# A change to a kernel

A Trainium2 kernel in raw Bass. Each change is traced through the code before it is run; then its result is given, and at the end why.

## The inputs

From the reference program:

~~~python
kernel_name = 'mk_gnn_ffn_d2_gnn_r32_cc86c4'
~~~

The reference program's inputs, by name, type and shape:

~~~text
x: float32 [256, 512]
src: int32 [4352]
dst: int32 [4352]
edge_attr_512: float32 [4352, 512]
L0_gnn_W: float32 [512, 512]
L0_gnn_b: float32 [512]
L0_gnn_diffusion_weights: float32 [4]
L0_ffn_Wr: float32 [512, 4]
L0_ffn_br: float32 [4]
L0_ffn_Wgate: float32 [4, 512, 4]
L0_ffn_bgate: float32 [4, 4]
L0_ffn_W1: float32 [16, 512, 64]
L0_ffn_W3: float32 [16, 512, 64]
L0_ffn_W2: float32 [16, 64, 512]
L1_gnn_path_coeffs: float32 [64]
L1_gnn_path_indices: int32 [64, 3]
L1_ffn_controller: float32 [512, 16, 4]
L1_ffn_f1: float32 [512, 16, 4, 32]
L1_ffn_f2: float32 [16, 4, 32, 512]
~~~

## The kernel

This version passes the check below. Parts that the changes do not touch are left out, as marked.

~~~python
import concourse.bass as bass
from concourse import mybir
from contextlib import ExitStack
def graph_and_experts(nc, x, src, dst, edge, gnn_w, gnn_b, diff_w, wr, br, wgate, bgate,
                      w1, w3, w2, coef, paths, ctrl, f1, f2, out):
    F32, BF16, I32 = mybir.dt.float32, mybir.dt.bfloat16, mybir.dt.int32
    ALU, ACT, AX = mybir.AluOpType, mybir.ActivationFunctionType, mybir.AxisListType
    P = 128
    N, D = x.shape
    H = N // P
    KC = D // P
    E = src.shape[0]
    T = E // P
    NP = coef.shape[0]
    U = 32
    NS = D // U
    G = wr.shape[1]
    EX = wgate.shape[1]
    HC = w2.shape[0] // P
    STEPS = diff_w.shape[0] - 1
    TG = 16
    NG = N // TG
    ES = ctrl.shape[1]
    FC = f2.shape[0] // P
    EQ = ES // FC
    FE = P // EQ
    PH = P // TG
    ROWQ = 4
    RQ = P // ROWQ
    EQX = EX // ROWQ
    QF = FC // EQ
    GR = 32 // TG
    NR = P // 32
    BLOCKS = [10, 14, 10]
    FIRST = [0, 10, 24]
    KEPT = [8, 6, 4]
    PT = 4
    PE_TILES = BLOCKS[0]
    PT2 = [k - PT for k in KEPT]
    ROW_PATHS = -(-NP // 3)
    COL_PATHS = -(-NP // 6)
    assert NS ** 6 <= 2 ** 24
    LEAD, REST_LEAD = 6, 11
    NB = len(BLOCKS)
    QT = -(-PE_TILES // 4)
    BMAX = max(BLOCKS)
    LATE = FIRST[2]
    SLOTS = 12
    OWN_SLOTS, XN_SLOTS, PART_SLOTS = 5, 2, 3
    DR = 5
    BEHIND = 14
    DIRECT = [0, 8, 0]
    SPLIT = 8
    KEPT_AT = BLOCKS[2] - KEPT[2] - (BLOCKS[2] - SPLIT)
    OH_A, OH_B = 7, 9
    STEP_W = N + 2
    assert sum(BLOCKS) == T and STEPS == 3
    with ExitStack() as ctx:
        def sb(name, shape, dt=F32):
            return ctx.enter_context(nc.sbuf_tensor(name, shape, dt))
        def sem(name):
            return ctx.enter_context(nc.semaphore(name))
        psum = ctx.enter_context(nc.psum_tensor("psum", [P, 8 * 512], F32))
        bank = [psum[:, i * 512:(i + 1) * 512] for i in range(8)]
        def path_sums(k):
            return psum[:, 4 * 512:].rearrange("p (s e) -> p s e", e=PT * U)[:, bass.ds(k, 1), :].rearrange("p o e -> p (o e)")
        def more_sums(b, k):
            n = PT2[b] * U
            return psum[:, 0:NS * n].rearrange("p (s e) -> p s e", e=n)[:, bass.ds(k, 1), :].rearrange("p o e -> p (o e)")
        xs = sb("xs", [P, H, D])
        xn = sb("xn", [P, H, D])
        edges = sb("edges", [P, T, D])
        src_t = sb("src_t", [P, H, PE_TILES * P], BF16)
        xn_rows = nc.dram_tensor("xn_rows", [N, D], F32, kind="Internal").ap()
# ... lines 75 to 94 left out
        def extra_slots(room, n):
            return room[:, 0:n * BMAX * U].rearrange("p (s t u) -> p s t u", s=n, u=U)
# ... lines 97 to 101 left out
        def slot(n):
            return slots[n % SLOTS]
        def direct(b, p):
            return p < DIRECT[b]
        def carve(base, dt_size=4):
# ... lines 107 to 124 left out
        take = carve(big[:, :])
        w_sb = take([KC, D])
        w1_sb = take([KC, w1.shape[1]])
        w3_sb = take([KC, w3.shape[1]])
        w2_sb = take([HC, D])
        src_oh = take([T, N], BF16)
# ... lines 131 to 144 left out
        take = carve(late)
        xnT = take([KC, N])
        bias_b = take([D])
        eye = take([H, N])
        adj = take([H, N])
        cur = take([H, D])
        cmat = take([H, N])
        link_b = take([H, N], BF16)
# ... lines 153 to 156 left out
        series, series2 = (xparts[:, k].rearrange("p h d -> p (h d)").bitcast(F32).rearrange("p (h n) -> p h n", h=H)
                           for k in range(2))
        src_bc = carve(small)([PE_TILES * P], BF16)
        rest = carve(small)([H, D])
        take = carve(late)
        take([KC, N])
        hT = take([HC, N])
        gate = [take([N]), take([N])]
# ... lines 165 to 168 left out
        dw_b = take([STEPS + 1])
        route_bias = take([G + EX])
        tw_sb = take([H * EX])
        w_cat = take([KC, G + EX])
        take = carve(edges[:, 0:LATE, :].rearrange("p t f -> p (t f)"))
        f1_sb = take([KC, f1.shape[1]])
        f2_lo = take([6, D])
        ctrl_sb = take([KC, ES])
        f2_hi = carve(late)([FC - 6, D])
        take = carve(big[:, :])
        set_of, row_sets, row_group = take([EQ]), take([P // EQ]), take([PH])
        group_of, pair_of = take([PH]), take([GR])
        set_wide, group_wide = take([P]), take([P])
        xnT2 = take([KC, N])
        logit = take([P])
        top = take([PH])
        permT = take([P])
        permT_b = take([P], BF16)
        perm_r = take([H, FC, GR, EQ])
        yT = take([KC, FC, NG * EQ])
        back = take([H, QF, P])
        hid_x = take([2, EQ, P])
        hid_bd = take([FC, NG * EQ])
        made_rows = take([QF, H, D])
        def load_words(engine, lo, n):
            regs = [engine.alloc_register(f"{engine.engine.name}_word{load_words.made + i}") for i in range(n)]
            load_words.made += n
            engine.load(regs, path_w[0:1, lo:lo + n])
            return [engine.snap(r, donate=True, min_val=0, max_val=NS ** 6 - 1) for r in regs]
        load_words.made = 0
        def moved(engine, value, top):
            reg = engine.alloc_register(f"{engine.engine.name}_moved{load_words.made}")
            load_words.made += 1
            engine.reg_mov(reg, value)
            return engine.snap(reg, donate=True, min_val=0, max_val=top)
        def move_word(engine, words, i):
            words[i] = moved(engine, words[i], NS ** 6 - 1)
        def column(word, field):
            v = word
            if field:
                v = v // NS ** field
            if field < 5:
                v = v % NS
            return nc.s_assert_within(v, 0, NS - 1,
                                      skip_runtime_bounds_check_because="segment numbers are below the segments")
        def segment(ap, seg):
            return ap.rearrange("p t (s u) -> p t s u", u=U)[:, :, bass.ds(seg, 1), :].rearrange("p t o u -> p t (o u)")
        def first_column(words, p):
            return column(words[p % ROW_PATHS], 2 * (p // ROW_PATHS))
        def out_column(words, p):
            return column(words[p % ROW_PATHS], 2 * (p // ROW_PATHS) + 1)
        def single_column(words, p):
            return column(words[p // 6], p % 6)
        def scatter_order(b):
            tiles = [FIRST[b] + i % BLOCKS[b] for i in range(KEPT[b], KEPT[b] + BLOCKS[b])]
            return [(FIRST[b] + i, t) for i, t in enumerate(tiles)]
        def tile_sums(b, t):
            i = t - FIRST[b]
            return kept_sums[b][:, i, :] if i < KEPT[b] else rest_sums[b][:, i - KEPT[b], :]
        def scatter_paths(b):
            n = BLOCKS[b - 1] if b else 0
            return [1 + i * (NP - 4) // n for i in range(n)]
        scatter_tile = {n: t for b in range(NB) for n, t in scatter_order(b)}
        split_tiles = [t for _, t in scatter_order(NB - 1)][BLOCKS[NB - 1] - SPLIT:]
        def gather_bank(t):
            return bank[(0, 1, 2, 4, 5, 6, 7, 3)[t % 8]]
        def copied_before(t):
            return (t + 1) // 2
        def sum_banks(b):
            return [4, 5, 6, 7] + list(range(PT2[b]))
        def banks_before(b):
            return sum(len(sum_banks(i)) for i in range(b))
        def rows_bank(q, h):
            return bank[(6, 7, 0, 1, 2, 3, 4, 5)[H * q + h]]
        def f2_sb(c):
            return f2_lo[:, c, :] if c < 6 else f2_hi[:, c - 6, :]
# ... lines 245 to 249 left out
        made = sem("made")
        const = sem("const")
        chain = sem("chain")
        var_ready, root_ready = sem("var_ready"), sem("root_ready")
# ... lines 254 to 256 left out
        shift_v, shift_a = sem("shift_v"), sem("shift_a")
        h_ps, h_ready = sem("h_ps"), sem("h_ready")
        bc_ps, bc_copied, src_made = sem("bc_ps"), sem("bc_copied"), sem("src_made")
        cnt_ps, link_ready, sym_ps, adj_ready = (sem(n) for n in ("cnt_ps", "link_ready", "sym_ps", "adj_ready"))
        cmat_ready, s2_ps, s3_ps, series_ready, series2_ready = (
            sem(n) for n in ("cmat_ready", "s2_ps", "s3_ps", "series_ready", "series2_ready"))
# ... lines 263 to 285 left out
        def by_vector(t):
            return t % 3 == 2
        def halves(ap):
            return ap.rearrange("(h p) f -> p h f", p=P)
        def rows(ap):
            return ap.rearrange("(c p) n -> p c n", p=P)
        edge_v = edge.rearrange("(p t) f -> p t f", p=P)
        @block.sync
        def _(sp):
# ... lines 295 to 297 left out
            sp.dma_start(w_sb, rows(gnn_w)).then_inc(w_in, 16)
            sp.dma_start(bias_b, gnn_b.rearrange("(o n) -> o n", o=1).broadcast_to([P, D])).then_inc(bias_in, 16)
            sp.dma_start(dw_b, diff_w.rearrange("(o n) -> o n", o=1).broadcast_to([P, STEPS + 1])).then_inc(bias_in, 16)
            sp.dma_start(route_bias[:, 0:G], br.rearrange("(o n) -> o n", o=1).broadcast_to([P, G])).then_inc(small_in, 16)
# ... lines 302 to 320 left out
            w = f1.shape[1] // 2
            for i in range(2 * KC):
                sp.wait_ge(mults, NP * (NB - 1) + 4 + 5 * i)
                sp.dma_start(f1_sb[:, i // 2, i % 2 * w:(i % 2 + 1) * w], rows(f1)[:, i // 2, i % 2 * w:(i % 2 + 1) * w])\
# ... lines 325 to 335 left out
        def _(pool):
            def eye_of(ap, base, made_at):
                pool.wait_ge(made, made_at)
                return nc.gpsimd.affine_select(out=ap, in_=ap, compare_op=ALU.not_equal, fill=1.0, base=base,
                                               pattern=[[-1, ap.shape[-1]]], channel_multiplier=1)
            nc.gpsimd.memset(ident[:], 0.0).then_inc(made, 1)
            nc.gpsimd.memset(ident_b, 0.0).then_inc(made, 1)
            nc.gpsimd.memset(eye, 0.0).then_inc(made, 1)
            nc.gpsimd.memset(zero_b[:], 0.0).then_inc(const, 1)
            nc.gpsimd.iota(iota_w[:], pattern=[[1, STEP_W]], base=0, channel_multiplier=0,
                           allow_small_or_imprecise_dtypes=True).then_inc(const, 1)
            nc.gpsimd.iota(node_id[:], pattern=[[P, H]], base=0, channel_multiplier=1,
                           allow_small_or_imprecise_dtypes=True).then_inc(const, 1)
            nc.gpsimd.memset(eps[:], 1e-5).then_inc(const, 1)
            eye_of(ident[:], 0, 1).then_inc(const, 1)
            eye_of(ident_b, 0, 2).then_inc(const, 1)
            for h in range(H):
                eye_of(eye[:, h, :], P * h, 3).then_inc(const, 1)
            pool.wait_ge(xn_ready, 2 * H)
            nc.gpsimd.memset(spread, 0.0).then_inc(made, 1)
# ... lines 356 to 360 left out
            def gather_rows(b):
                if b == 1:
                    pool.wait_ge(xn_out, 16 * H)
                else:
                    pool.wait_ge(mults, NP * (b - 1))
                for i in range(BLOCKS[b]):
                    nc.gpsimd.indirect_dma_start(
                        out=x1g[b % 2][:, i, :], out_offset=None, in_=xn_rows,
                        in_offset=bass.IndirectOffsetOnAxis(ap=idx_i[:, 0, FIRST[b] + i:FIRST[b] + i + 1], axis=0))\
                        .then_inc(row_in[b], 16)
# ... lines 371 to 385 left out
        def _(act):
            def root_of_variance(n, h):
                act.wait_ge(var_ready, H * n + h + 1)
                nc.scalar.activation(root[:, h:h + 1], mv[:, h, 1:2], ACT.Sqrt, bias=eps[:]).then_inc(root_ready, 1)
            def copy_xnT(stage, to):
                act.wait_ge(xnT_ps, 2 * stage + 1)
                nc.scalar.activation(to[:, 0:2, :].rearrange("p c n -> p (c n)"), bank[0], ACT.Copy)\
                    .then_inc(xnT_ready, 1)
            act.wait_ge(const, 4)
            def copy_broadcast(lo, hi):
                for q in range(lo, hi):
                    n = min(4, PE_TILES - 4 * q) * P
                    act.wait_ge(bc_ps, q + 1)
                    nc.scalar.activation(src_bc[:, q * 512:q * 512 + n], bank[6 + q % 2][:, 0:n], ACT.Copy)\
                        .then_inc(bc_copied, 1)
            nc.scalar.activation(root[:, H:H + 1], eps[:], ACT.Sqrt)
            scalar_tiles = [t for t in range(T) if not by_vector(t)]
            def make_steps(lo, hi):
                for t in scalar_tiles[lo:hi]:
                    nc.scalar.activation(steps[:, t, :], iota_w[:], ACT.Sign, bias=idx_f[:, 2, t:t + 1], scale=-1.0)\
                        .then_inc(steps_a, 1)
# ... lines 407 to 442 left out
            def copy_gathered(t):
                act.wait_ge(gat_ps, t + 1)
                nc.scalar.activation(x1g[0][:, t, :], gather_bank(t), ACT.Copy).then_inc(gathered, 1)
            def one_hot(n):
                if n >= DR:
                    act.wait_ge(scattered, n - DR + 1)
                nc.scalar.activation(dst_oh[:, n % DR, :], dst_ohb[:, scatter_tile[n], :], ACT.Copy).then_inc(dst_made, 1)
            def scattered_at(n):
                b = max(i for i in range(NB) if FIRST[i] <= n)
                return NP * (b + 1) + scatter_paths(b + 1)[n - FIRST[b]]
# ... lines 453 to 517 left out
            kept_banks = len(sum_banks(NB - 1))
            for i in range(SPLIT + 1):
                if i == KEPT_AT:
                    act.wait_ge(block_out, banks_before(NB))
                if i < SPLIT:
                    nc.scalar.activation(sum_parts[:, i, 0, :], tile_sums(NB - 1, split_tiles[i]), ACT.Copy).then_inc(hi_done, 1)
                if i:
                    act.wait_ge(left_done, i)
                    nc.scalar.activation(sum_parts[:, i - 1, 1, :], tile_sums(NB - 1, split_tiles[i - 1]), ACT.Copy)\
                        .then_inc(mid_done, 1)
                    if i < KEPT_AT:
                        copy_sums(NB - 1, (i - 1) * kept_banks // (KEPT_AT - 1), i * kept_banks // (KEPT_AT - 1))
            def keep_x3(h):
                act.wait_ge(xn_ready, 3 * H + h + 1)
                nc.scalar.activation(xs[:, h, :], bank[2 + h], ACT.Copy).then_inc(x3_ready, 1)
            for h in range(H):
                root_of_variance(3, h)
            keep_x3(0)
            copy_xnT(2, xnT2)
            keep_x3(1)
            for i in range(0, H * NR, 2):
                act.wait_ge(y_ps, i + 1)
                nc.scalar.activation(yT[:, :, :, 8 * i:8 * i + 8].rearrange("p k c n -> p (k c) n"),
                                     bank[i].rearrange("p (a n) -> p a n", n=GR * EQ), ACT.Copy).then_inc(y_even, 1)
            def keep_hidden(k):
                act.wait_ge(hidT_ps, k + 1)
                nc.scalar.activation(hid_bd[:, 8 * k:8 * k + 8, :].rearrange("p c n -> p (c n)"), bank[4 + k], ACT.Copy)\
                    .then_inc(bd_made, 1)
            keep_hidden(0)
            for q in range(QF):
                if q == 1:
                    keep_hidden(1)
                act.wait_ge(rows_ps, H * q + 1)
                nc.scalar.activation(made_rows[:, q, 0, :], rows_bank(q, 0), ACT.Copy).then_inc(rows_h0, 1)
        @block.vector
        def _(dve):
            links = [0]
            lns = [0]
            def link(ins):
                links[0] += 1
                ins.then_inc(chain, 1)
                dve.wait_ge(chain, links[0])
            def variance(h, of=xs[:]):
                link(nc.vector.bn_stats(out=stats[:, h, :], in_=of[:, h, :]))
                nc.vector.bn_aggr(out=mv[:, h, :], in_=stats[:, h, :]).then_inc(var_ready, 1)
            def normalise(h, of=xs[:]):
                lns[0] += 1
                dve.wait_ge(root_ready, lns[0])
                link(nc.vector.reciprocal(rstd[:, h:h + 1], root[:, h:h + 1]))
                nc.vector.tensor_scalar(xn[:, h, :], of[:, h, :], mv[:, h, 0:1], rstd[:, h:h + 1],
                                        ALU.subtract, ALU.mult).then_inc(xn_ready, 1)
            def copy_xnT(stage, to):
                dve.wait_ge(xnT_ps, 2 * stage + 2)
                nc.vector.tensor_copy(to[:, 2:4, :].rearrange("p c n -> p (c n)"), bank[1]).then_inc(xnT_ready, 1)
            def one_hots(lo, hi):
                for t in range(lo, hi):
                    nc.vector.tensor_scalar(src_oh[:, t, :], iota_b, idx_f[:, 0, t:t + 1], None, ALU.is_equal)\
                        .then_inc(onehot, 1)
                    if by_vector(t):
                        nc.vector.tensor_scalar(steps[:, t, :], iota_w[:], idx_f[:, 2, t:t + 1], None, ALU.is_le)\
                            .then_inc(steps_v, 1)
            def dst_one_hots(lo, hi):
                for t in range(lo, hi):
                    nc.vector.tensor_scalar(dst_ohb[:, t, :], iota_b, idx_f[:, 1, t:t + 1], None, ALU.is_equal)\
                        .then_inc(dst_hot, 1)
            dve.wait_ge(idx_in, 32)
            nc.vector.tensor_copy(src_b, idx_i[:, 0]).then_inc(idx_ready, 1)
            nc.vector.tensor_scalar(idx_f[:, 2], idx_i[:, 1], 0.5, None, ALU.add).then_inc(idx_ready, 1)
            nc.vector.tensor_copy(idx_f[:, 0:2], idx_i).then_inc(idx_ready, 1)
            dve.wait_ge(idx_ready, 3)
            dve.wait_ge(const, 3)
            one_hots(0, OH_A)
            dve.wait_ge(x_in, 16)
            for h in range(H):
                variance(h)
            one_hots(OH_A, OH_B)
            for h in range(H):
                normalise(h)
            one_hots(OH_B, T)
            dve.wait_ge(cnt_ps, 1)
            nc.vector.tensor_copy(shifted[:, 1, :], bank[5][:, 1:N + 1]).then_inc(shift_v, 1)
            for h in range(H):
                dve.wait_ge((shift_a, shift_v)[h], 1)
                nc.vector.tensor_tensor(link_b[:, h, :], bank[4 + h][:, 0:N], shifted[:, h, :], ALU.is_gt)\
                    .then_inc(link_ready, 1)
            def src_one_hots(lo, hi):
                for q in range(lo, hi):
                    n = min(4, PE_TILES - 4 * q) * P
                    dve.wait_ge(bc_copied, q + 1)
                    for h in range(H):
                        nc.vector.tensor_scalar(src_t[:, h, q * 512:q * 512 + n], src_bc[:, q * 512:q * 512 + n],
                                                node_id[:, h:h + 1], None, ALU.is_equal).then_inc(src_made, 1)
            dve.wait_ge(bias_in, 32)
            src_one_hots(0, 1)
            dve.wait_ge(sym_ps, 1)
            for h in range(H):
                last = nc.vector.scalar_tensor_tensor(out=adj[:, h, :], in0=bank[0][:, h * N:(h + 1) * N], scalar=0.5,
                                                      in1=eye[:, h, :], op0=ALU.is_gt, op1=ALU.add,
                                                      accum_out=rsum[:, h, :])
                last.then_inc(adj_ready, 1)
            dve.wait_ge(adj_ready, H)
            link(nc.vector.tensor_scalar(rsum, rsum, 1.0, None, ALU.max))
            link(nc.vector.reciprocal(rinv, rsum))
            for h in range(H):
                nc.vector.tensor_scalar(cmat[:, h, :], adj[:, h, :], rinv[:, h, :], None, ALU.mult).then_inc(cmat_ready, 1)
            link(nc.vector.tensor_scalar(series2, adj, dw_b[:, 2:3], None, ALU.mult))
            nc.vector.tensor_scalar(series, adj, dw_b[:, 1:2], None, ALU.mult).then_inc(chain, 1)
            nc.vector.tensor_scalar(w0sum, rsum, dw_b[:, 0:1], None, ALU.mult).then_inc(chain, 1)
            links[0] += 2
            dve.wait_ge(chain, links[0])
            for h in range(H):
                link(nc.vector.scalar_tensor_tensor(out=series[:, h, :], in0=eye[:, h, :], scalar=w0sum[:, h, :],
                                                    in1=series[:, h, :], op0=ALU.mult, op1=ALU.add))
            dve.wait_ge(h_ps, 1)
            nc.vector.tensor_tensor(cur[:, 0, :], bank[2], bias_b, ALU.add).then_inc(h_ready, 1)
            src_one_hots(1, 2)
            dve.wait_ge(s2_ps, 1)
            for h in range(H):
                nc.vector.scalar_tensor_tensor(out=series2[:, h, :], in0=bank[1][:, h * N:(h + 1) * N], scalar=dw_b[:, 3:4],
                                               in1=series2[:, h, :], op0=ALU.mult, op1=ALU.add).then_inc(series2_ready, 1)
            dve.wait_ge(h_ps, 2)
            nc.vector.tensor_tensor(cur[:, 1, :], bank[3], bias_b, ALU.add).then_inc(h_ready, 1)
            src_one_hots(2, 3)
            dve.wait_ge(s3_ps, 1)
            for h in range(H):
                nc.vector.tensor_tensor(series[:, h, :], series[:, h, :], bank[4][:, h * N:(h + 1) * N], ALU.add)\
                    .then_inc(series_ready, 1)
            for h in range(H):
                dve.wait_ge(relu_done, h + 1)
                link(nc.vector.tensor_tensor(xs[:, h, :], xs[:, h, :], xn[:, h, :], ALU.add))
                variance(h)
            for h in range(H):
                normalise(h)
            copy_xnT(1, xnT)
            dve.wait_ge(small_in, 16 * 5)
            R = H * (1 + G)
            sm = [0]
            def room(n):
                v = small[:, sm[0]:sm[0] + n]
                sm[0] += n
                return v
            prob = room(R * G)
            p2 = prob.rearrange("p (r k) -> p r k", k=G)
            dve.wait_ge(logit_ps, 1)
            link(nc.vector.tensor_tensor(prob.rearrange("p (h k) -> p h k", h=H),
                                         bank[6][:, 0:R * G].rearrange("p (h k) -> p h k", h=H),
                                         route_bias.rearrange("p (o k) -> p o k", o=1).broadcast_to([P, H, G + EX]), ALU.add))
            mx = room(R).rearrange("p (r o) -> p r o", o=1)
            link(nc.vector.tensor_reduce(mx, p2, AX.X, ALU.max))
            nc.vector.tensor_tensor(p2, p2, mx.broadcast_to([P, R, G]), ALU.subtract).then_inc(route_in, 1)
            dve.wait_ge(exp_done, 1)
            link(nc.vector.tensor_reduce(mx, p2, AX.X, ALU.add))
            link(nc.vector.reciprocal(mx, mx))
            link(nc.vector.tensor_tensor(p2, p2, mx.broadcast_to([P, R, G]), ALU.mult))
            def pairs():
                return room(R * G * G).rearrange("p (r i j) -> p r i j", i=G, j=G)
            gt, eq = pairs(), pairs()
            low = room(G * G).rearrange("p (i j) -> p i j", j=G)
            for i in range(G):
                for j in range(G):
                    last = nc.vector.memset(low[:, i, j:j + 1], 1.0 if j < i else 0.0)
            link(last)
            pj = p2.rearrange("p r (o k) -> p r o k", o=1).broadcast_to([P, R, G, G])
            pi = p2.rearrange("p r (k o) -> p r k o", o=1).broadcast_to([P, R, G, G])
            link(nc.vector.tensor_tensor(gt, pj, pi, ALU.is_gt))
            link(nc.vector.tensor_tensor(eq, pj, pi, ALU.is_equal))
            link(nc.vector.tensor_tensor(
                eq.rearrange("p r i j -> p r (i j)"), eq.rearrange("p r i j -> p r (i j)"),
                low.rearrange("p (o i) j -> p o (i j)", o=1).broadcast_to([P, R, G * G]), ALU.mult))
            link(nc.vector.tensor_tensor(gt, gt, eq, ALU.add))
            rank = room(R * G).rearrange("p (r k) -> p r k", k=G)
            link(nc.vector.tensor_reduce(rank.rearrange("p r (k o) -> p r k o", o=1), gt, AX.X, ALU.add))
            first, second = (room(R * G).rearrange("p (r k) -> p r k", k=G) for _ in range(2))
            s1, s2, keep = (room(R).rearrange("p (r o) -> p r o", o=1) for _ in range(3))
            link(nc.vector.scalar_tensor_tensor(out=first, in0=rank, scalar=0.0, in1=p2, op0=ALU.is_equal, op1=ALU.mult))
            link(nc.vector.scalar_tensor_tensor(out=second, in0=rank, scalar=1.0, in1=p2, op0=ALU.is_equal, op1=ALU.mult))
            link(nc.vector.tensor_reduce(s1, first, AX.X, ALU.add))
            link(nc.vector.tensor_reduce(s2, second, AX.X, ALU.add))
            link(nc.vector.tensor_tensor(keep, s1, s2, ALU.add))
            link(nc.vector.tensor_scalar(keep, keep, 0.9, None, ALU.is_le))
            link(nc.vector.tensor_tensor(s2, s2, keep, ALU.mult))
            link(nc.vector.tensor_tensor(second, second, keep.broadcast_to([P, R, G]), ALU.mult))
            link(nc.vector.tensor_tensor(first, first, second, ALU.add))
            link(nc.vector.scalar_tensor_tensor(out=s1, in0=s1, scalar=1e-9, in1=s2, op0=ALU.add, op1=ALU.add))
            link(nc.vector.reciprocal(s1, s1))
            link(nc.vector.tensor_tensor(first, first, s1.broadcast_to([P, R, G]), ALU.mult))
            tw = tw_sb.rearrange("p (h g k) -> p h g k", h=H, g=G)
            fh = first.rearrange("p (h r) k -> p h r k", h=H)
            for h in range(H):
                nc.vector.scalar_tensor_tensor(
                    out=tw[:, h], in0=fh[:, h, 0, :].rearrange("p (k o) -> p k o", o=1).broadcast_to([P, G, G]),
                    scalar=float(G) ** -0.5, in1=fh[:, h, 1:, :], op0=ALU.mult, op1=ALU.mult).then_inc(tw_ready, 1)
            def pack_paths():
                def part(lo, n):
                    return path_w[:, lo:lo + n].rearrange("o (n k) -> o n k", k=1)
                dve.wait_ge(path_in, 16)
                for field in range(1, 6):
                    for at, count, every in ((0, ROW_PATHS, 2), (ROW_PATHS, COL_PATHS, 1), (ROW_PATHS + COL_PATHS, COL_PATHS, 1)):
                        if every == 2:
                            of, k0, k = [range(f // 2 * count, min(f // 2 * count + count, NP)) for f in (0, field)], 0, (0, 2)[field % 2]
                        else:
                            of, k0 = [range(f, NP, 6) for f in (0, field)], 1 if at == ROW_PATHS else 2
                            k = k0
                        first, more = of
                        n = len(more)
                        last = nc.vector.scalar_tensor_tensor(
                            out=part(at, n), in0=path_i[:, more.start:more.stop:more.step, k:k + 1], scalar=float(NS ** field),
                            in1=part(at, n) if field > 1 else path_i[:, first.start:first.stop:first.step, k0:k0 + 1],
                            op0=ALU.mult, op1=ALU.add)
                        last.then_inc(packed if field == 5 else chain, 1)
                    if field < 5:
                        links[0] += 3
                        dve.wait_ge(chain, links[0])
            def hidden(c):
                dve.wait_ge(gated, c + 1)
                nc.vector.tensor_tensor(hT[:, c, :], gate[c % 2], bank[2 + c % 4][:, N:2 * N], ALU.mult).then_inc(hid, 1)
            for c in range(HC):
                if c == 2:
                    dve.wait_ge(twT_ps, 1)
                    for j in range(ROWQ):
                        nc.vector.tensor_copy(twT[j * RQ:j * RQ + EX, :], bank[7][0:EX, 0:N]).then_inc(twT_ready, 1)
                hidden(c)
                if c == 0:
# ... lines 741 to 748 left out
            for h in range(H):
                dve.wait_ge(down_ps, h + 1)
                nc.vector.tensor_tensor(xs[:, h, :], xs[:, h, :], bank[2 + h], ALU.add).then_inc(x2_ready, 1)
                dve.wait_ge(x2_ready, h + 1)
                variance(h)
# ... lines 754 to 769 left out
            def multiply(n):
# ... lines 771 to 794 left out
                nc.vector.tensor_tensor(v, segment(xg[:, 0:tiles, :], first_column(words[b], p)), v, ALU.mult).then_inc(mults, 1)
            def add(n):
                b, p = divmod(n, NP)
                if p == 0:
                    dve.wait_ge(mults, n + 1)
                    dve.wait_ge(cleared[b], 1 if b < NB - 1 else BLOCKS[b] - KEPT[b])
                if n:
                    dve.wait_ge(sums, n)
                v = segment(rest_sums[b], out_column(words[b], p))
                nc.vector.tensor_tensor(v, v, slot(n)[:, KEPT[b]:BLOCKS[b], :], ALU.add).then_inc(sums, 1)
            multiply(0)
            for n in range(NP * NB):
                if n + 1 < NP * NB:
                    multiply(n + 1)
                add(n)
            for i in range(SPLIT + 1):
                if i < SPLIT:
                    v = tile_sums(NB - 1, split_tiles[i])
                    dve.wait_ge(hi_done, i + 1)
                    nc.vector.tensor_tensor(v, v, sum_parts[:, i, 0, :], ALU.subtract).then_inc(left_done, 1)
                if i:
                    dve.wait_ge(mid_done, i)
                    nc.vector.tensor_tensor(sum_parts[:, i - 1, 2, :], tile_sums(NB - 1, split_tiles[i - 1]),
                                            sum_parts[:, i - 1, 1, :], ALU.subtract).then_inc(lo_done, 1)
            dve.wait_ge(mults, NP * NB)
            def fold(to, of, k):
                return nc.vector.tensor_reduce(to.rearrange("p (e o) -> p e o", o=1), of.rearrange("p (a e) -> p e a", e=k), AX.X,
                                               ALU.add)
            def count_runs(to, of, k):
                return nc.vector.tensor_reduce(to.rearrange("p (e o) -> p e o", o=1), of.rearrange("p (e a) -> p e a", e=k), AX.X,
                                               ALU.add)
            link(fold(set_of, ident[:], EQ))
            link(count_runs(row_sets, ident[:], P // EQ))
            link(fold(row_group, row_sets, PH))
            link(count_runs(group_of, ident[:], PH))
            fold(pair_of, group_of, GR).then_inc(row_masks, 1)
            nc.vector.tensor_copy(set_wide.rearrange("p (e f) -> p e f", f=FE),
                                  set_of.rearrange("p (e o) -> p e o", o=1).broadcast_to([P, EQ, FE])).then_inc(row_masks, 1)
            nc.vector.tensor_copy(group_wide.rearrange("p (g t) -> p g t", t=TG),
                                  row_group.rearrange("p (g o) -> p g o", o=1).broadcast_to([P, PH, TG])).then_inc(row_masks, 1)
            x3 = psum[:, 2 * 512:4 * 512].rearrange("p (h d) -> p h d", h=H)
            for h in range(H):
                dve.wait_ge(half_done, h + 1)
                variance(h, x3)
            for h in range(H):
                normalise(h, x3)
            copy_xnT(2, xnT2)
            dve.wait_ge(sel_ready, 3)
            dve.wait_ge(lg_ps, 1)
            link(nc.vector.scalar_tensor_tensor(out=logit, in0=tie[:], scalar=1e-6 / (TG - 1), in1=bank[4][:, 0:P],
                                                op0=ALU.mult, op1=ALU.add))
            lg = logit.rearrange("p (g t) -> p g t", t=TG)
            tp = top.rearrange("p (g o) -> p g o", o=1)
            link(nc.vector.tensor_reduce(tp, lg, AX.X, ALU.max))
            nc.vector.tensor_tensor(permT.rearrange("p (g t) -> p g t", t=TG), lg, tp.broadcast_to([P, PH, TG]), ALU.is_equal)\
                .then_inc(perm_ready, 1)
            dve.wait_ge(perm_ready, 1)
            nc.vector.tensor_copy(permT_b, permT).then_inc(perm_ready, 1)
            dve.wait_ge(row_masks, 3)
            dve.wait_ge(pt_ps, 1)
            for k in range(GR):
                nc.vector.tensor_scalar(perm_r[:, :, :, k, :].rearrange("p h c e -> p (h c) e"),
                                        bank[5][:, 0:P].rearrange("p (c e) -> p c e", e=EQ), pair_of[:, k:k + 1], None, ALU.mult)\
                    .then_inc(bd_ready, 1)
            for i in range(1, H * NR, 2):
                dve.wait_ge(y_ps, i + 1)
                nc.vector.tensor_copy(yT[:, :, :, 8 * i:8 * i + 8].rearrange("p k c n -> p (k c) n"),
                                      bank[i].rearrange("p (a n) -> p a n", n=GR * EQ)).then_inc(y_odd, 1)
            for h in range(H):
                dve.wait_ge(pf_ps, h + 1)
                nc.vector.tensor_tensor(
                    back[:, h], bank[h].rearrange("p (a n) -> p a n", n=P),
                    group_wide.rearrange("p (a n) -> p a n", a=1).broadcast_to([P, QF, P]), ALU.mult).then_inc(back_ready, 1)
            for k in range(2):
                dve.wait_ge(in_ps, k + 1)
                nc.vector.scalar_tensor_tensor(
                    out=hid_x[:, k], in0=bank[2 + k].rearrange("p (a n) -> p a n", n=P), scalar=0.0,
                    in1=set_wide.rearrange("p (a n) -> p a n", a=1).broadcast_to([P, EQ, P]),
                    op0=ALU.max, op1=ALU.mult).then_inc(hid_made, 1)
            for q in range(QF):
                dve.wait_ge(rows_ps, H * q + 2)
                nc.vector.tensor_copy(made_rows[:, q, 1, :], rows_bank(q, 1)).then_inc(rows_h1, 1)
            for h in range(H):
                dve.wait_ge(res_ps, h + 1)
                nc.vector.tensor_tensor(xs[:, h, :], xs[:, h, :], bank[6 + h], ALU.add).then_inc(fin, 1)
        @block.tensor
        def _(pe):
            mm = nc.tensor.matmul
            def keep_warm(to, n):
                for _ in range(n):
                    mm(to[:, 0:N], zero_b[:], iota_b, start=True, stop=True)
            def transpose_xn(stage):
                for h in range(H):
                    if stage:
                        keep_warm(bank[5], ((29, 2), (18, 2))[stage - 1][h])
                    pe.wait_ge(xn_ready, H * (stage if stage < 2 else 3) + h + 1)
                    for kc in range(KC):
                        last = nc.tensor.transpose(bank[kc // 2][:, (kc % 2) * N + h * P:(kc % 2) * N + (h + 1) * P],
                                                   xn[:, h, kc * P:(kc + 1) * P], ident[:])
                        if h == H - 1 and kc % 2 == 1:
                            last.then_inc(xnT_ps, 1)
                if stage:
                    keep_warm(bank[5], 8)
                    pe.wait_ge(xnT_ready, 2 * (stage + 1))
            pe.wait_ge(const, 4 + 2 + H)
            keep_warm(bank[3], 10)
            pe.wait_ge(idx_ready, 1)
            def broadcast(q):
                if q >= 2:
                    pe.wait_ge(bc_copied, q - 1)
                for t in range(4 * q, min(4 * q + 4, PE_TILES)):
                    last = mm(bank[6 + q % 2][:, (t % 4) * P:(t % 4 + 1) * P], src_b[:, t:t + 1].broadcast_to([P, P]),
                              ident_b, start=True, stop=True)
                last.then_inc(bc_ps, 1)
            def count(lo, hi):
                for t in range(lo, hi):
                    pe.wait_ge(onehot, t + 1)
                    if by_vector(t):
                        pe.wait_ge(steps_v, sum(by_vector(i) for i in range(t + 1)))
                    else:
                        pe.wait_ge(steps_a, sum(not by_vector(i) for i in range(t + 1)))
                    for h in range(H):
                        last = mm(bank[4 + h][:, 0:STEP_W], src_oh[:, t, h * P:(h + 1) * P], steps[:, t, :],
                                  start=t == 0, stop=t == T - 1)
                if hi == T:
                    last.then_inc(cnt_ps, 1)
            for q in range(2):
                broadcast(q)
            count(0, OH_B)
            transpose_xn(0)
            for q in range(2, QT):
                broadcast(q)
            def project(h, lo, hi):
                for kc in range(lo, hi):
                    last = mm(bank[2 + h], xnT[:, kc, h * P:(h + 1) * P], w_sb[:, kc, :], start=kc == 0, stop=kc == KC - 1)
                if hi == KC:
                    last.then_inc(h_ps, 1)
            def square(to, left, right, done, ready):
                for h in range(H):
                    for c in range(H):
                        pe.wait_ge(ready, c + 1)
                        last = mm(to[:, h * N:(h + 1) * N], left[:, c, h * P:(h + 1) * P], right[:, c, :],
                                  start=c == 0, stop=c == H - 1)
                last.then_inc(done, 1)
            count(OH_B, 18)
            pe.wait_ge(xnT_ready, 2)
            pe.wait_ge(w_in, 16)
            project(0, 0, 1)
            count(18, 26)
            project(0, 1, 2)
            count(26, T)
            project(0, 2, 3)
            pe.wait_ge(link_ready, H)
            for h in range(H):
                for c in range(H):
                    o = bank[0][:, h * N + c * P:h * N + (c + 1) * P]
                    mm(o, ident_b, link_b[:, h, c * P:(c + 1) * P], start=True, stop=False)
                    last = mm(o, link_b[:, c, h * P:(h + 1) * P], ident_b, start=False, stop=True)
            last.then_inc(sym_ps, 1)
            project(0, 3, KC)
            project(1, 0, 1)
            square(bank[1], adj, cmat, s2_ps, cmat_ready)
            project(1, 1, KC)
            square(bank[4], cmat, series2, s3_ps, series2_ready)
            pe.wait_ge(h_ready, H)
            pe.wait_ge(bc_copied, QT)
            for h in range(H):
                for c in range(H):
                    pe.wait_ge(series_ready, c + 1)
                    last = mm(bank[6 + h], series[:, c, h * P:(h + 1) * P], cur[:, c, :], start=c == 0, stop=c == H - 1)
                last.then_inc(diff_ps, 1)
            transpose_xn(1)
            pe.wait_ge(small_in, 16 * 5)
            for h in range(H):
                for kc in range(KC):
                    last = mm(bank[6][:, h * (G + EX):(h + 1) * (G + EX)], xnT[:, kc, h * P:(h + 1) * P], w_cat[:, kc, :],
                              start=kc == 0, stop=kc == KC - 1)
            last.then_inc(logit_ps, 1)
            pe.wait_ge(w1_in, 16)
            pe.wait_ge(w3_in, 16)
            for c in range(HC):
                if c >= 4:
                    pe.wait_ge(hid, c - 3)
                for n, w in enumerate((w1_sb, w3_sb)):
                    for kc in range(KC):
                        last = mm(bank[2 + c % 4][:, n * N:(n + 1) * N], w[:, kc, c * P:(c + 1) * P], xnT[:, kc, :],
                                  start=kc == 0, stop=kc == KC - 1)
                last.then_inc(up_ps, 1)
                if c == 4:
                    pe.wait_ge(tw_ready, H)
                    for h in range(H):
                        last = nc.tensor.transpose(bank[7][0:EX, h * P:(h + 1) * P], tw_sb[:, h * EX:(h + 1) * EX], ident[:])
                    last.then_inc(twT_ps, 1)
                if c == 5:
                    pe.wait_ge(twT_ready, ROWQ)
                    pe.wait_ge(sel_ready, 1)
                    for i in range(HC // ROWQ):
                        for j in range(ROWQ):
                            last = mm(bank[(0, 1, 6, 7)[j]][:, i * N:(i + 1) * N],
                                      spread[j * RQ:j * RQ + EX, 2 * i:2 * i + 2, :].rearrange("k e n -> k (e n)"),
                                      twT[j * RQ:j * RQ + EX, :], start=True, stop=True)
                            if i == HC // ROWQ - 1:
                                last.then_inc(tw_ps, 1)
            pe.wait_ge(w2_in, 16)
            for h in range(H):
                for c in range(HC):
                    if h == 0 and c % 2 == 0:
                        pe.wait_ge(hid_w, c // 2 + 1)
                    last = mm(bank[2 + h], hT[:, c, h * P:(h + 1) * P], w2_sb[:, c, :], start=c == 0, stop=c == HC - 1)
                last.then_inc(down_ps, 1)
            def gather_part(t, h, k):
                last = mm(gather_bank(t), src_t[:, h, t * P:(t + 1) * P], xparts[:, k, h, :],
                          start=h == 0 and k == 0, stop=h == H - 1 and k == 2)
                if h == H - 1 and k == 2:
                    last.then_inc(gat_ps, 1)
            def gather(t):
                if t % 2 == 0:
                    pe.wait_ge(gathered, copied_before(t - 7))
                else:
                    pe.wait_ge(gathered_odd, (t - 7) // 2)
                for h in range(H):
                    for k in range(3):
                        gather_part(t, h, k)
            def scatter(b, n, t):
                if n == FIRST[b]:
                    pe.wait_ge(sums, NP * (b + 1))
                if t == FIRST[b] or n == 0:
                    pe.wait_ge(block_out, banks_before(b + 1))
                if n == 0:
                    for h in range(H):
                        mm(bank[2 + h], ident[:], xs[:, h, :], start=True, stop=False)
                pe.wait_ge(dst_made, n + 1)
                for h in range(H):
                    last = mm(bank[2 + h], dst_oh[:, n % DR, h * P:(h + 1) * P], tile_sums(b, t), start=False, stop=False)
                last.then_inc(scattered, 1)
            def scatter_split(i):
                pe.wait_ge(lo_done, i + 1)
                for h in range(H):
                    for k in range(3):
                        last = mm(bank[2 + h], dst_ohb[:, split_tiles[i], h * P:(h + 1) * P], sum_parts[:, i, k, :],
                                  start=False, stop=i == SPLIT - 1 and k == 2)
                    if i == SPLIT - 1:
                        last.then_inc(half_done, 1)
            pe.wait_ge(src_made, 2 * QT)
            pe.wait_ge(part_a, 2)
            pe.wait_ge(part_r, 2)
            pe.wait_ge(x2_ready, 1)
            for t in range(8):
                if t == 7:
                    pe.wait_ge(x2_ready, H)
                for k in range(3):
                    gather_part(t, 0, k)
            for k in range(3):
                pe.wait_ge((part_a, part_a, part_r)[k], (3, 4, 4)[k])
                for t in range(8):
                    gather_part(t, 1, k)
            for t in range(8, BLOCKS[0]):
                gather(t)
            pe.wait_ge(packed, 3)
            words = load_words(pe, ROW_PATHS + COL_PATHS, COL_PATHS)
            for b in range(NB):
                scatters = scatter_order(b - 1) if b else []
                scatter_at = scatter_paths(b)
                if b == 0:
                    pe.wait_ge(gathered, copied_before(BLOCKS[0]))
# ... lines 1060 to 1090 left out
            pe.wait_ge(ctrl_in, 16)
            for kc in range(KC):
                for h in range(H):
                    last = mm(bank[4][h * ES:(h + 1) * ES, 0:P], ctrl_sb[:, kc, :], xnT2[:, kc, h * P:(h + 1) * P],
                              start=kc == 0, stop=kc == KC - 1)
            last.then_inc(lg_ps, 1)
            keep_warm(bank[7], 11)
            pe.wait_ge(perm_ready, 1)
            nc.tensor.transpose(bank[5][:, 0:P], permT, ident[:]).then_inc(pt_ps, 1)
            keep_warm(bank[7], 5)
            pe.wait_ge(bd_ready, GR)
            pe.wait_ge(x3_ready, H)
            for h in range(H):
                for kc in range(KC):
                    for r in range(NR):
                        last = mm(bank[NR * h + r][:, kc * P:(kc + 1) * P], xn[32 * r:32 * r + 32, h, kc * P:(kc + 1) * P],
                                  perm_r[32 * r:32 * r + 32, h].rearrange("p c g e -> p (c g e)"), start=True, stop=True)
                        if kc == KC - 1:
                            last.then_inc(y_ps, 1)
            pe.wait_ge(y_even, 1)
# ... lines 1111 to 1118 left out
            pe.wait_ge(y_even, 2)
            keep_warm(bank[2], 10)
            pe.wait_ge(y_even, H * NR // 2)
            pe.wait_ge(y_odd, H * NR // 2)
            pe.wait_ge(f1_in, 16 * 2 * KC)
            def transpose_hidden(k):
                pe.wait_ge(hid_made, k + 1)
                for i in range(EQ):
                    last = nc.tensor.transpose(bank[4 + k][:, i * P:(i + 1) * P], hid_x[:, k, i, :], ident[:])
                last.then_inc(hidT_ps, 1)
            for k in range(2):
                for i in range(EQ):
                    if k and i == EQ // 2:
                        transpose_hidden(0)
                    for kc in range(KC):
                        for j in range(2):
                            c = 8 * k + 2 * i + j
                            last = mm(bank[2 + k][64 * j:64 * j + 64, i * P:(i + 1) * P], yT[:, kc, c, :],
                                      f1_sb[:, kc, c * P:(c + 1) * P], start=kc == 0, stop=kc == KC - 1)
                last.then_inc(in_ps, 1)
            pe.wait_ge(f2_in, 16 * 3)
# ... lines 1140 to 1156 left out
def kernel(**inputs):
# ... lines 1158 to 1161 left out
    E, D, HID = a["L0_ffn_W1"].shape
# ... lines 1163 to 1173 left out
    args = [nc.dram_tensor(f"in_{k}", v.shape, mybir.dt.from_np(v.dtype), kind="ExternalInput").ap()
            for k, v in arrays.items()]
    out = nc.dram_tensor("out", a["x"].shape, mybir.dt.float32, kind="ExternalOutput").ap()
# ... lines 1177 to 1180 left out
~~~

## The check

Each version is built for the chip and then run in the instruction-level simulator with its race detector on. The run must end, and the outputs must be finite and agree with the reference within bounds. A version can fail by a data race, a semaphore race, a deadlock, NaN or inf, wrong values, a read of memory that it has not written, or a refusal by the build. The simulator fills memory that was never written with NaN and refuses most reads of bytes that still belong to an earlier tile.

## Change 1, to the kernel above

~~~diff
--- before.py
+++ after.py
@@ -628,20 +628,19 @@
             for h in range(H):
                 link(nc.vector.scalar_tensor_tensor(out=series[:, h, :], in0=eye[:, h, :], scalar=w0sum[:, h, :],
                                                     in1=series[:, h, :], op0=ALU.mult, op1=ALU.add))
+            dve.wait_ge(s2_ps, 1)
+            for h in range(H):
+                nc.vector.scalar_tensor_tensor(out=series2[:, h, :], in0=bank[1][:, h * N:(h + 1) * N], scalar=dw_b[:, 3:4],
+                                               in1=series2[:, h, :], op0=ALU.mult, op1=ALU.add).then_inc(series2_ready, 1)
             dve.wait_ge(h_ps, 1)
             nc.vector.tensor_tensor(cur[:, 0, :], bank[2], bias_b, ALU.add).then_inc(h_ready, 1)
-            src_one_hots(1, 2)
-            dve.wait_ge(s2_ps, 1)
-            for h in range(H):
-                nc.vector.scalar_tensor_tensor(out=series2[:, h, :], in0=bank[1][:, h * N:(h + 1) * N], scalar=dw_b[:, 3:4],
-                                               in1=series2[:, h, :], op0=ALU.mult, op1=ALU.add).then_inc(series2_ready, 1)
+            src_one_hots(1, 3)
+            dve.wait_ge(s3_ps, 1)
+            for h in range(H):
+                nc.vector.tensor_tensor(series[:, h, :], series[:, h, :], bank[4][:, h * N:(h + 1) * N], ALU.add)\
+                    .then_inc(series_ready, 1)
             dve.wait_ge(h_ps, 2)
             nc.vector.tensor_tensor(cur[:, 1, :], bank[3], bias_b, ALU.add).then_inc(h_ready, 1)
-            src_one_hots(2, 3)
-            dve.wait_ge(s3_ps, 1)
-            for h in range(H):
-                nc.vector.tensor_tensor(series[:, h, :], series[:, h, :], bank[4][:, h * N:(h + 1) * N], ALU.add)\
-                    .then_inc(series_ready, 1)
             for h in range(H):
                 dve.wait_ge(relu_done, h + 1)
                 link(nc.vector.tensor_tensor(xs[:, h, :], xs[:, h, :], xn[:, h, :], ALU.add))
@@ -896,8 +895,9 @@
                 if stage:
                     keep_warm(bank[5], 8)
                     pe.wait_ge(xnT_ready, 2 * (stage + 1))
-            pe.wait_ge(const, 4 + 2 + H)
-            keep_warm(bank[3], 10)
+            pe.wait_ge(const, 2)
+            keep_warm(bank[3], 6)
+            pe.wait_ge(const, 4 + 2)
             pe.wait_ge(idx_ready, 1)
             def broadcast(q):
                 if q >= 2:
@@ -940,10 +940,8 @@
             pe.wait_ge(xnT_ready, 2)
             pe.wait_ge(w_in, 16)
             project(0, 0, 1)
-            count(18, 26)
-            project(0, 1, 2)
-            count(26, T)
-            project(0, 2, 3)
+            count(18, T)
+            project(0, 1, 3)
             pe.wait_ge(link_ready, H)
             for h in range(H):
                 for c in range(H):
@@ -954,13 +952,14 @@
             project(0, 3, KC)
             project(1, 0, 1)
             square(bank[1], adj, cmat, s2_ps, cmat_ready)
-            project(1, 1, KC)
+            project(1, 1, KC - 1)
             square(bank[4], cmat, series2, s3_ps, series2_ready)
-            pe.wait_ge(h_ready, H)
+            project(1, KC - 1, KC)
             pe.wait_ge(bc_copied, QT)
             for h in range(H):
                 for c in range(H):
                     pe.wait_ge(series_ready, c + 1)
+                    pe.wait_ge(h_ready, c + 1)
                     last = mm(bank[6 + h], series[:, c, h * P:(h + 1) * P], cur[:, c, :], start=c == 0, stop=c == H - 1)
                 last.then_inc(diff_ps, 1)
             transpose_xn(1)
~~~

### Trace

1. Hunks in order.
- Hunk 1 (vector): the `series2` update (waits `s2_ps`, reads `bank[1]`) moves ahead of the `cur[:, 0]` add. `src_one_hots(1, 2)` and `(2, 3)` merge into `(1, 3)`. The `series` update (waits `s3_ps`, reads `bank[4]`) moves ahead of the `cur[:, 1]` add (waits `h_ps` 2, reads `bank[3]`).
- Hunk 2 (tensor): `const` is waited at 2, six warm-up matmuls go to `bank[3]` instead of ten, then `const` is waited at 6 instead of `4 + 2 + H`.
- Hunk 3 (tensor): `count(18, T)` then `project(0, 1, 3)` replace an interleaving of the same calls.
- Hunk 4 (tensor): `project(1, ...)` is split so that its last chunk follows the square into `bank[4]`. `h_ready` is waited at `c + 1` inside the diffusion loop instead of at H in front of it.

2. Constants. Columns 0..N-1 of `bank[0]` for h=0 and N..2N-1 for h=1 fill one bank of 512 in `square`, and `copy_xnT` pairs two chunks per bank and covers four chunks, so N = 256, H = 2 and KC = 4. `PE_TILES` = 10 gives QT = 3.

3. Hunk 1: can the new order deadlock against the tensor queue? That queue issues `project(0, 3, KC)` (`h_ps` 1), `project(1, 0, 1)`, the square into `bank[1]` (`s2_ps`), `project(1, 1, 3)`, the square into `bank[4]` (waits `series2_ready` 1 and 2, raises `s3_ps`), `project(1, 3, 4)` (`h_ps` 2). Vector waits `s2_ps`, raises `series2_ready` twice, waits `h_ps` 1 (already issued earlier on the tensor queue), makes one-hots, waits `s3_ps`, then `h_ps` 2. Each wait is met by an instruction whose own predecessors do not need a later vector instruction. `src_one_hots(1, 3)` needs `bc_copied` 2 and 3. The scalar lines that call `copy_broadcast` are left out. The printed tensor code makes all three broadcasts before `project(0, 0, 1)`, and the former order also needed `bc_copied` 3 before `series_ready`. No cycle is visible.

4. Are the operands of the moved vector instructions complete? `series2` is first written under `link`, which waits its own `chain` increment, so the in-place update reads finished data. `series` gets its `eye` term under `link` for h=0 and h=1, before the moved adds. `dw_b` and `bias_b` are covered by `dve.wait_ge(bias_in, 32)`. Nothing is lost here.

5. PSUM banks in the moved order. While vector reads `bank[1]` after `s2_ps`, tensor writes `bank[3]` for `project(1, 1, 3)` and then waits `series2_ready`. While vector reads `bank[2]`, tensor writes `bank[4]` and `bank[3]`. While vector reads `bank[4]`, tensor may write `bank[3]`, then `bank[6]`. The Trainium skill's page "PSUM — Partial Sum Buffer" makes a collision a matter of bank and quadrant, and these banks differ at every point. The group in `bank[3]` stays open across the square into `bank[4]`, but its `start` clears only its own bank, so the partial sum survives. `bank[4]` itself was read by the link comparison, closed by `pe.wait_ge(link_ready, H)`.

6. Hunk 4, diffusion loop. For h=0, c=0 the waits are `series_ready` 1 and `h_ready` 1; c=1 asks 2 and 2. `cur[:, 0]` gives the first `h_ready` and `cur[:, 1]` the second, in vector queue order, so each index matches its reader. For h=1 the waits are already met. `bank[6]` was used by broadcasts 0 and 2 and is freed by `pe.wait_ge(bc_copied, QT)`, which remains. `bank[7]` likewise.

7. Hunk 3. `count(18, T)` reads tiles in the same order and raises `cnt_ps` at hi == T. `project(0, 1, 3)` does kc 1 and 2, and kc 3 follows later with `stop`. Every kc of 0..3 is run once for h=0, and for h=1 the ranges 0..1, 1..3, 3..4 also cover each once. Values are unchanged.

8. Hunk 2, first wait. Pool raises `const` in this order: `zero_b` 1, `iota_w` 2, `node_id` 3, `eps` 4, `ident` 5, `ident_b` 6, `eye` h=0 7, `eye` h=1 8. The six warm-ups read `zero_b` and `iota_b`. The definition of `iota_b` is left out; vector reads it after `const` 3 and the only iota covering N columns is `iota_w`, so a view of that buffer at 2 is consistent. All increments come from one engine, and partial waits at 3 and 4 already exist, so no different increments can meet the wait in another order.

9. Second wait: `const` 6 covers `ident` and `ident_b`, which the tensor queue reads in broadcasts, transposes and the symmetric step. No printed tensor instruction reads `eye`. The question is whether another engine relied on the former wait at 8.

10. Readers of `eye`: vector, in `in1=eye[:, h, :]` of the `adj` instruction and `in0=eye[:, h, :]` of the `series` instruction. Vector's own waits on `const` stop at `dve.wait_ge(const, 3)`. Before the `adj` instruction vector also waits `idx_in`, `x_in`, `bias_in` (DMA), `root_ready`, `shift_a`, `bc_copied` (scalar), and `cnt_ps`, `sym_ps` (tensor). Formerly `sym_ps` came from a matmul behind the wait at 8, so reaching it implied that both `eye` writes had finished. Now the tensor chain implies only six increments.

11. Is there another path from Pool's `eye` writes to vector? Scalar's printed wait is `act.wait_ge(const, 4)`, before `eye`. Pool's next printed instruction after the `eye` loop is a wait on `xn_ready`, an edge from vector to Pool, the wrong direction. `spread`'s increment of `made` comes later, and vector's `sel_ready` wait stands far below. Part of the scalar block is left out, but nothing printed there waits above 4.

12. Does `const` 6 on Pool imply that `eye` is done because the queue is in order? The `eye` selects are issued after `ident_b`, so completion of `ident_b` says nothing about them. In time they probably finish long before the `adj` step, so values would likely be right. The ordering, however, is missing: Pool writes `eye[:, 0]` and `eye[:, 1]` and vector reads them with no semaphore edge. A race detector judges order rather than elapsed time. The Trainium skill's architecture page says that engines run in parallel and synchronize only through semaphores.

13. Weighing. The reordered matmuls, banks and waits close. The dropped `H` in the `const` wait removes the only printed edge that carried the `eye` writes to vector, and the first unordered access is the `adj` instruction at h=0. The forecast is a data race on `eye`; the remaining chance of a pass rests on an unprinted scalar wait that could carry the order.

Verdict before the run: it fails with a data race (chance of passing: 10 in 100).

### Result

The version failed with a data race.

~~~text
RaceCondition: Single-core race (core 0)
READ(edges) without proper synchronization with prior op WRITE(edges) which is Pool instruction #15, but this READ is only synchronized with Pool instructions through #14.
Prior Instruction I-132 :  PL TensorScalarAffineSelect out=[dt.float32@edges_set+13824:[[17408, 128], [1, 256]]] in=[R[Pool_val_1065353216_133], dt.float32@edges_set+13824:[[17408, 128], [1, 256]]] base=0 pattern=[[-1, 256]] channel_multiplier=1 compare_op=AluOpType.not_equal fill_value=nan  update:S[const]++1
Current Instruction I-3094 : DVE TensorScalarPtr wait:S[sym_ps]>=1 out=[dt.float32@edges_set+14336:[[17408, 128], [1, 256]], dt.float32@edges_set+16640:[[17408, 128], [1, 1]]] in=[dt.float32@psum_set:[[4096, 128], [1, 256]], 0.5, dt.float32@edges_set+13824:[[17408, 128], [1, 256]]] op0=AluOpType.is_gt reverse0=False op1=AluOpType.add reverse1=False apply_transpose=False is_tensor_scalar_addr=False is_scalar_tensor_tensor=True is_tensor_tensor_scan=False negate_second_output=False  update:S[adj_ready]++1
~~~

## Trying a fix

Steps 9 to 11 found this fault. Pool instruction #15 is the first `eye` select, the one with `base=0`. The `adj` instruction behind `sym_ps` inherits Pool only through #14, the `ident_b` select, which raises `const` to 6. Vector, the reader, must itself wait for `const` 8.

~~~diff
--- before.py
+++ after.py
@@ -610,4 +610,5 @@
             dve.wait_ge(bias_in, 32)
             src_one_hots(0, 1)
+            dve.wait_ge(const, 4 + 2 + H)
             dve.wait_ge(sym_ps, 1)
             for h in range(H):
~~~

Vector now waits for all eight printed `const` increments before it first reads `eye`, and its `series` reads follow in the same queue. Tensor keeps its short waits and its new order. No deadlock arises, since Pool's eight instructions need only Pool's own `made` counts. What remains is a second fault behind the first: a left-out DMA or scalar line may have relied on the old order of `h_ps`, `s3_ps` or `series_ready`. Chance of passing: 88 in 100.

The patched version passed the check.

The patch cures the fault, and no printed line of the change is given up. The pass shows that the check finds no second fault behind the first; the patched version was not run on a chip, and no hunk was tested alone. That Pool's #14 is the `ident_b` select is inferred from the `const` count, since the message gives #14 no name. Vector need not itself wait, as the try said it must: raising the tensor queue's wait to 8 ahead of the symmetric step would restore the order through `sym_ps`; that was not run. The forecast's remaining doubt concerned left-out lines.

## Why change 1 failed

The rule that decides the case is the Trainium skill's: engines synchronize only through semaphores. Before the change vector inherited the order from the tensor queue, whose wait for all eight `const` increments stood ahead of the matmuls that raise `sym_ps`. On a chip the hazard is real, but the write is issued so much earlier that a stale read is unlikely; not run.

The trace in hindsight. The forecast was right. Steps 9 to 11 decided it, and step 13 named the access that the message shows. Step 2 has one slip: `square` writes `bank[1]` and `bank[4]`, while `bank[0]` is filled by the symmetric step; the constants drawn from it stand. Step 8 rested on the left-out definition of `iota_b`, and steps 3 and 11 on left-out scalar lines. The result settles step 11's doubt, since no unseen wait carried the order. The patched version keeps the wait at 2 and the reordered blocks, so the check accepts those as well.

To carry over. When a semaphore wait on one engine is lowered because that engine does not need the last increments, list every other engine that reads or overwrites what those increments announce, and find whether its order ran through the lowered wait.
